# A change to a kernel

A Trainium2 kernel in raw Bass. Each change is traced through the code before it is run; then its result is given, and at the end why.

## The kernel

This version passes the check below. Parts that the changes do not touch are left out, as marked.

~~~python
from contextlib import ExitStack
import concourse.bass as bass
from concourse import mybir
F32 = mybir.dt.float32
BF16 = mybir.dt.bfloat16
I32 = mybir.dt.int32
U8 = mybir.dt.uint8
ALU = mybir.AluOpType
ACT = mybir.ActivationFunctionType
AX = mybir.AxisListType.X
P = 128
NEG = -1.0e30
EPS = 1e-5
HG = 4
Q_PARTS = (0, 0, 1, 1, 0, 2)
K_PARTS = (0, 1, 0, 1, 2, 0)
MX_BANKS, ST_BANKS, PV_BANKS = (0, 1, 2), (3, 4, 5), (6, 7)
def program(nc, x, ctxt, mask, Wq, bq, Wk, bk, Wv, bv, Wo, bo, W_cross, shift_w, gate,
            xWq, xWk, xWv, xWo, w_gate, w_up, w_down, out):
    B, S, D = x.shape
    S2 = ctxt.shape[1]
    H, HD = W_cross.shape[0], W_cross.shape[1]
    MS = shift_w.shape[1]
    HID = w_gate.shape[0]
    KT = D // P
    HT = HID // P
    CH = 512
    J = CH // P
    G = B * H // HG
    GB = H // HG
    HP = P // HD
    SK = 96
    R = len(Q_PARTS) * HD
# ... lines 34 to 38 left out
    assert (D, HD, S, S2 <= SK, HG * VW, NCH) == (256, 16, 1024, True, P, 2 * B)
    def dram(name, shape, dt):
        return nc.dram_tensor(name, shape, dt, kind="Internal").ap()
    qk3 = dram("qk3", (2, 3, G, HG * HD, S), BF16)
# ... lines 43 to 52 stand in the diff
    mv = mask.rearrange("b (h j p) k -> (b h) p j k", j=J, p=P)
    root = ExitStack()
    with root:
        scope = [root]
        def sb(name, shape, dt=F32):
            return scope[0].enter_context(nc.sbuf_tensor(name, shape, dt))
        def sem(name):
            return scope[0].enter_context(nc.semaphore(name))
        bank = [root.enter_context(nc.psum_tensor(f"bank{i}", [P, 512], F32)) for i in range(8)]
# ... lines 62 to 83 left out
        with ExitStack() as st:
# ... lines 85 to 122 left out
            s_k = sem("w_k")
# ... lines 124 to 129 stand in the diff
            jobs = []
            def turned(src, dst, nk, no):
# ... lines 132 to 151 left out
            def _(sp):
# ... lines 153 to 155 left out
                with nc.allow_non_contiguous_dma(reason="biases on partitions, a few hundred words"):
                    sp.dma_start(bq_c[:], cols(bq)).then_inc(s_in, 16)
                    sp.dma_start(qkb[:, 1, :], cols(bk)).then_inc(s_in, 16)
                    for t in range(KT):
                        hs = slice(t * HP, (t + 1) * HP)
                        sp.dma_start(sw[:, t, :], shift_w[hs, None, :].to_broadcast([HP, HD, MS])).then_inc(s_in, 16)
                        sp.dma_start(gt[:, t:t + 1],
                                     gate[hs].rearrange("(h a b) -> h a b", a=1, b=1).to_broadcast([HP, HD, 1])).then_inc(s_in, 16)
                sp.dma_start(bv_b[:], bv.rearrange("(a n) -> a n", a=1).to_broadcast([P, D])).then_inc(s_in, 16)
                sp.dma_start(bo_b[:], bo.rearrange("(a n) -> a n", a=1).to_broadcast([P, D])).then_inc(s_in, 16)
                sp.dma_start(xwq[:], xWq.rearrange("(t p) n -> p t n", p=P)).then_inc(s_in, 16)
                sp.dma_start(xwo[:], xWo.rearrange("(t p) n -> p t n", p=P)).then_inc(s_in, 16)
                for dst, src in ((ig, w_gate), (iu, w_up), (idn, w_down), (xwk, xWk), (xwv, xWv)):
                    sp.dma_start(dst[:], src.rearrange("(t p) n -> p t n", p=P)).then_inc(s_in2, 16)
                sp.dma_start(cn[:], ctxt.rearrange("b s d -> s b d")).then_inc(s_in2, 16)
                sp.wait_ge(s_k, 3 * KT)
# ... lines 172 to 178 stand in the diff
                    sp.dma_start(xvs[b * GB:(b + 1) * GB].rearrange("g k c -> k g c"),
                                 vx[:, b].rearrange("k h c -> k (h c)").rearrange("k (g c) -> k g c", g=GB)).then_inc(s_out, 16)
# ... lines 181 to 186 stand in the diff
                nc.gpsimd.memset(ident[:], 0.0).then_inc(s_g, 1)
# ... lines 188 to 291 left out
            def _(t_):
# ... lines 293 to 331 left out
                for b in range(B):
                    for k in range(KT):
                        m = nc.tensor.matmul(bank[(N_XK + b) % NB][0:S2, 0:D], c_t[:, k, b, :], xwv[:, k, :],
# ... lines 335 to 340 stand in the diff
                chunk(b, 1, True)
            chunk(B - 1, 0, True)
            chunk(B - 1, 1, False)
        def moments(v, s_sum, c, src, stat, mom, ve):
            for j in range(J):
                nc.vector.bn_stats(stat[:, j], src[:, j]).then_inc(s_sum, 1)
# ... lines 347 to 358 left out
        with ExitStack() as st:
# ... lines 360 to 364 left out
            rstd = sb("a_rstd", [P, 2, J])
            xn = sb("a_xn", [P, 2, J, D])
            xnt = sb("a_xnt", [P, 2, KT, CH])
            parts = sb("a_parts", [P, 2, 4, 3, CH], BF16)
            rest = sb("a_rest", [P, 4, CH])
            vst = sb("a_vst", [P, 2, J, H, VW])
            ld = [sem(f"a_ld{u}") for u in range(2)]
# ... lines 372 to 381 left out
            so = [sem(f"a_so{u}") for u in range(2)]
# ... lines 383 to 402 left out
                def chunk(b, u, more, load):
                    c = 2 * b + u
                    for n in range(4):
                        sp.wait_ge(s_lo, 4 + 4 * c + n + 1)
                        sp.dma_start(
                            qk3[n // 2, :, bass.ds(b * GB + 2 * (n % 2), 2), :, u * CH:(u + 1) * CH]
                            .rearrange("c g r t -> (g r) c t"),
                            parts[:, u, n]).then_inc(so[u], 16)
                    sp.wait_ge(s_ve, 2 + 2 * c + 2)
                    for j in range(J):
                        sp.dma_start(
                            vs[bass.ds(b * GB, GB), (u * J + j) * P:(u * J + j + 1) * P, :].rearrange("g p c -> p g c"),
                            vst[:, u, j].rearrange("p h c -> p (h c)").rearrange("p (g c) -> p g c", g=GB)).then_inc(vo[u], 16)
                    if load:
                        sp.wait_ge(s_xn, 2 * J + J * c + J)
                        sp.dma_start(xin[:, u], xv[bass.ds(c + 2, 1)].rearrange("a p j d -> (a p) j d")).then_inc(ld[u], 16)
# ... lines 419 to 428 left out
            def _(v):
# ... lines 430 to 449 left out
                def chunk(b, u, more):
                    c = 2 * b + u
                    nb, nu = b + u, 1 - u
# ... lines 453 to 474 left out
            def _(g):
                def power(b, u):
                    c = 2 * b + u
                    g.wait_ge(s_sum, NSUM * (c + 1))
                    g.wait_ge(s_xn, J * c + J)
                    nc.gpsimd.tensor_tensor(rstd[:, u], ve[:, u], mhalf[:], ALU.pow).then_inc(s_pow, 1)
# ... lines 481 to 485 left out
                def chunk(b, u, more):
                    low(b, u, 0)
                    low(b, u, 1)
                    if more:
                        power(b + u, 1 - u)
                    low(b, u, 2)
                    low(b, u, 3)
# ... lines 493 to 503 left out
                def chunk(b, u, more):
                    c = 2 * b + u
                    a.wait_ge(so[u], 64 * (b + 1))
                    for n in range(4):
                        a.wait_ge(s_qk, 4 * c + n + 1)
                        nc.scalar.activation(parts[:, u, n, 0], bank[QKB[n]][:], ACT.Identity,
                                             bias=qkb[:, n // 2, n % 2:n % 2 + 1]).then_inc(s_hi, 1)
                    if more:
                        turned(b + u, 1 - u)
# ... lines 513 to 516 left out
            def _(t):
# ... lines 518 to 535 left out
                def chunk(b, u, more):
                    c = 2 * b + u
                    t.wait_ge(s_xt, 2 + 2 * c + 2)
                    for n in range(4):
                        t.wait_ge(s_r, 4 * c + n + 1)
                        w_ = (wq_t, wk_t)[n // 2]
                        for k in range(KT):
                            m = nc.tensor.matmul(bank[QKB[n]][:], w_[:, k, (n % 2) * P:(n % 2 + 1) * P],
                                                 xnt[:, u, k], start=(k == 0), stop=(k == KT - 1))
                        m.then_inc(s_qk, 1)
                    values(b, u, 0)
                    if more:
                        turn(b + u, 1 - u)
                    values(b, u, 1)
# ... lines 550 to 556 stand in the diff
            NPS = 12
            mx_units = []
            for half in range(2):
# ... lines 560 to 568 left out
            n_half = sum(1 for m in mx_units if m[0] == 0)
            st_units, sets = [], []
            for half in range(2):
                kts = range(4 * half + 4) if causal else range(1)
                for kt in kts:
# ... lines 574 to 578 left out
                    st_units += [(half, kt, h, hb, q0, n, diag) for h in range(0, HG, hb)]
                    sets.append((half, kt, first, len(st_units), kt == kts[0], kt == kts[-1], q0, n, hb))
# ... lines 581 to 600 stand in the diff
                scope[0] = st
                stq = sb(name + "stq", [P, GB, 2, HG, 512], BF16)
                stk = sb(name + "stk", [P, GB, HG, KW], BF16)
                va = sb(name + "va", [KP, GB, NKT, HG * VW])
                prob = sb(name + "prob", [KP, NPS, 512])
                u_ = sb(name + "u", [P, 2, S])
# ... lines 607 to 613 stand in the diff
                s_mxf = sem(name + "s_mxf")
# ... lines 615 to 636 stand in the diff
                    sp.sem_inc(s_ex, 3)
                    sp.sem_inc(s_pv, NPS)
                    sp.sem_inc(s_u, 2)
                    for i in range(2):
# ... lines 641 to 654 stand in the diff
                    def maxima(b, i, c):
# ... lines 656 to 681 stand in the diff
                @block.gpsimd
                def _(g):
                    barrier(g, stage)
                @block.vector
                def _(v):
                    nc.vector.memset(stk[R:RM], -1.0).then_inc(s_set, 1)
                    def item(b, i, n):
                        g = b * GB + i
                        kind, m = ring[n]
# ... lines 691 to 697 stand in the diff
                                                src[:, 0:hb * w].rearrange("p (h w) -> p h w", h=hb),
                                                AX, ALU.max).then_inc(s_mxe, 1)
                        if m == n_half - 1 or m == len(mx_units) - 1:
                            parts_of_max(g, half, n)
                    def parts_of_max(g, c, n):
                        v.wait_ge(s_mxe, 3 + g * NMX + n + 1)
# ... lines 704 to 708 left out
                            m = mxv[:]
# ... lines 710 to 722 stand in the diff
                def _(a):
                    def outputs(b, i, c):
                        g = b * GB + i
                        if c == 0:
                            a.wait_ge(us[i % 2], 16 * (2 * b + i // 2 + 1))
# ... lines 728 to 734 stand in the diff
                            a.wait_ge(s_pv, g * NST + reused(u, NST, NPS))
                            nc.scalar.activation(prob[:, u % NPS, 0:hb * n], bank[ST_BANKS[u % 3]][0:KP, 0:hb * n],
                                                 ACT.Exp).then_inc(s_ex, 1)
                            if u == min(half_end[0] + LAG + 2, NST - 2):
                                outputs(b, i, 0)
                        outputs(b, i, 1)
                    steps(a, step)
                    barrier(a, stage)
                @block.tensor
                def _(t):
                    def item(b, i, n):
                        g = b * GB + i
                        kind, m = ring[n]
                        dst = bank[MX_BANKS[n % 3]]
# ... lines 749 to 756 left out
                        half, k, r, h0, hb, k0, w, diag = mx_units[m]
# ... lines 758 to 772 left out
                    def scores(b, i, u):
# ... lines 774 to 780 stand in the diff
                        for h in range(hb):
                            mm = nc.tensor.matmul(dst[0:KP, h * n:(h + 1) * n],
                                                  stk[0:RM, i, h0 + h, kt * KP:(kt + 1) * KP],
# ... lines 784 to 793 left out
                    def products(b, i, s):
                        g = b * GB + i
                        half, kt, first, end, fresh, last, q0, n, hb = sets[s]
                        if fresh:
                            t.wait_ge(s_u, 2 * g + half + 1)
                        t.wait_ge(s_ex, 3 + g * NST + end)
                        for h in range(HG):
                            mm = nc.tensor.matmul(bank[PV_BANKS[half]][h * VW:(h + 1) * VW, q0:512],
                                                  va[:, i, kt, h * VW:(h + 1) * VW],
                                                  prob[:, (first + h // hb) % NPS, (h % hb) * n:(h % hb + 1) * n],
# ... lines 804 to 829 stand in the diff
            stat = sb("c_stat", [P, 2, J, 6])
            mom = sb("c_mom", [P, 2, 6, J])
            ve = sb("c_ve", [P, 2, J])
            rstd = sb("c_rstd", [P, 2, J])
            allm = sb("c_allm", [P, 2, J])
            live = sb("c_live", [P, 2, J])
            meff = sb("c_meff", [P, 2, J, SK], BF16)
            xn = sb("c_xn", [P, 2, J, D])
            xnt = sb("c_xnt", [P, 2, KT, CH])
            parts = sb("c_parts", [P, 2, KT, 3, CH], BF16)
# ... lines 840 to 845 stand in the diff
            s_op = sem("c_op")
            s_x1 = sem("c_x1_")
            x1o = [sem(f"c_x1o{u}") for u in range(2)]
# ... lines 849 to 854 stand in the diff
            s_mts = sem("c_mts")
# ... lines 856 to 861 left out
            s_m = sem("c_m")
# ... lines 863 to 868 stand in the diff
                for s_, n in ((s_on, 2), (s_op, 4), (s_x1, 2), (s_me, 4), (s_xn, 8), (s_mtp, 2), (s_mts, 1),
                              (s_tr, 4), (s_xt, 2), (s_q, 4), (s_r, 2), (s_lo, 2)):
                    sp.sem_inc(s_, n)
# ... lines 872 to 895 stand in the diff
                    sp.dma_start(mts[bass.ds(b * GB, GB), :, u * CH:(u + 1) * CH].rearrange("g k t -> k g t"),
# ... lines 897 to 920 stand in the diff
                def power(b, u):
                    c = 2 * b + u
                    g.wait_ge(s_sum, NSUM * (c + 1))
                    g.wait_ge(s_xn, J * c + J)
                    nc.gpsimd.tensor_tensor(rstd[:, u], ve[:, u], mhalf[:], ALU.pow).then_inc(s_pow, 1)
                def low(b, u, n):
                    c = 2 * b + u
                    g.wait_ge(s_m, 2 * c + n + 1)
                    nc.gpsimd.tensor_tensor(parts[:, u, n, 2], rest[:, n], parts[:, u, n, 1],
# ... lines 930 to 941 stand in the diff
            @block.vector
# ... lines 943 to 958 stand in the diff
                def sums(b, u):
# ... lines 960 to 962 left out
                    for w in range(2):
                        v.wait_ge(s_op, 4 + 2 * c + w + 1)
# ... lines 965 to 968 left out
                    moments(v, s_sum, c, x1[:, u], stat[:, u], mom[:, u], ve[:, u])
# ... lines 970 to 977 stand in the diff
                                                ALU.subtract, ALU.mult).then_inc(s_xn, 1)
                def split(b, u, n):
# ... lines 980 to 982 left out
                    nc.vector.scalar_tensor_tensor(rest[:, n], bank[QB[n]][:], SCALE,
                                                   parts[:, u, n, 0], ALU.mult, ALU.subtract).then_inc(s_r, 1)
                    v.wait_ge(s_r, 2 + 2 * c + n + 1)
                    nc.vector.tensor_copy(parts[:, u, n, 1], rest[:, n]).then_inc(s_m, 1)
# ... lines 987 to 1001 stand in the diff
                barrier(v, 4)
            @block.scalar
            def _(a):
                def turned(b, u):
# ... lines 1006 to 1012 left out
# ... lines 1013 to 1019 stand in the diff
                    if more:
                        turned(b + u, 1 - u)
# ... lines 1022 to 1025 left out
            def _(t):
# ... lines 1027 to 1052 left out
                def chunk(b, u, more):
                    c = 2 * b + u
                    if more:
                        project(b + u, 1 - u)
                    t.wait_ge(s_xt, 2 + 2 * c + 2)
                    for n in range(KT):
                        t.wait_ge(s_r, 2 * c + n + 1)
                        for k in range(KT):
                            mm = nc.tensor.matmul(bank[QB[n]][:], xwq[:, k, n * P:(n + 1) * P], xnt[:, u, k],
                                                  start=(k == 0), stop=(k == KT - 1))
                        mm.then_inc(s_q, 1)
                    if more:
                        turn(b + u, 1 - u)
                project(0, 0)
# ... lines 1067 to 1077 stand in the diff
            stat = sb("e_stat", [P, 2, J, 6])
            mom = sb("e_mom", [P, 2, 6, J])
            ve = sb("e_ve", [P, 2, J])
            rstd = sb("e_rstd", [P, 2, J])
            xn = sb("e_xn", [P, 2, J, D])
            xnt = sb("e_xnt", [P, 2, KT, CH])
# ... lines 1084 to 1089 stand in the diff
            s_x2 = sem("e_x2_")
# ... lines 1091 to 1104 left out
            def _(sp):
                for s_, n in ((s_on, 2), (s_op, 4), (s_xn, 8), (s_tr, 4), (s_xt, 2), (s_gu, 12), (s_sg, 2),
                              (s_h, 2), (s_y, 2), (s_yo, 4)):
                    sp.sem_inc(s_, n)
                for u in range(2):
# ... lines 1110 to 1135 stand in the diff
            @block.gpsimd
# ... lines 1137 to 1144 stand in the diff
                    g.wait_ge(s_sum, NSUM * (c + 1))
                    g.wait_ge(s_xn, J * c + J)
# ... lines 1147 to 1163 stand in the diff
                        v.wait_ge(s_op, 4 + 2 * c + w + 1)
# ... lines 1165 to 1169 left out
                def normalise(b, u):
# ... lines 1171 to 1173 left out
                    for j in range(J):
                        nc.vector.tensor_scalar(xn[:, u, j], x2[:, u, j], mom[:, u, 0, j:j + 1], rstd[:, u, j:j + 1],
                                                ALU.subtract, ALU.mult).then_inc(s_xn, 1)
                def hidden(b, u, h):
# ... lines 1178 to 1181 left out
                    nc.vector.tensor_tensor(ht[:, h], bank[5 + 2 * (h % 2)][:], sg[:, h % 2], ALU.mult).then_inc(s_h, 1)
                def chunk(b, u, more):
# ... lines 1184 to 1191 stand in the diff
                        sums(nb, nu)
# ... lines 1193 to 1198 left out
                    for w in range(2):
                        v.wait_ge(s_y, 2 + 2 * c + w + 1)
# ... lines 1201 to 1207 stand in the diff
                barrier(v, 6)
# ... lines 1209 to 1216 left out
                def chunk(b, u, more):
                    c = 2 * b + u
                    for h in range(HT):
                        a.wait_ge(s_gu, 2 * HT + HT * c + h + 1)
                        a.wait_ge(s_h, HT * c + h + 1)
                        nc.scalar.activation(sg[:, h % 2], bank[4 + 2 * (h % 2)][:], ACT.Silu).then_inc(s_sg, 1)
                    if more:
                        turned(b + u, 1 - u)
# ... lines 1225 to 1269 left out
                def chunk(b, u, more):
                    c = 2 * b + u
                    t.wait_ge(s_xt, 2 + 2 * c + 2)
                    gate_up(b, u, 0)
                    gate_up(b, u, 1)
                    if more:
                        project(b + u, 1 - u)
                    for h in range(2, HT):
                        gate_up(b, u, h)
                    if more:
                        turn(b + u, 1 - u)
                    down(b, u, more)
# ... lines 1282 to 1289 left out
def kernel(**inputs):
# ... lines 1291 to 1295 left out
    for name in _INS:
        a = np.ascontiguousarray(inputs[name])
        arrays[name] = a
        args.append(nc.dram_tensor(name, a.shape, mybir.dt.from_np(a.dtype), kind="ExternalInput").ap())
# ... lines 1300 to 1303 left out
~~~

## The check

Each version is built for the chip and then run in the instruction-level simulator with its race detector on. The run must end, and the outputs must be finite and agree with the reference within bounds. A version can fail by a data race, a semaphore race, a deadlock, NaN or inf, wrong values, a read of memory that it has not written, or a refusal by the build. The simulator fills memory that was never written with NaN and refuses most reads of bytes that still belong to an earlier tile.

## Change 1, to the kernel above

~~~diff
--- before.py
+++ after.py
@@ -43,10 +43,13 @@
     vs = dram("vs", (G, S, HG * VW), F32)
     od = dram("od", (G, HG, 2, HD, S), F32)
     x1s = dram("x1s", (NCH, P, J, D), F32)
-    xq3 = dram("xq3", (3, G, HG * HD, S), BF16)
-    xk3 = dram("xk3", (3, G, HG * HD, SK), BF16)
+    xqs = dram("xqs", (R, G * HG, S), BF16)
+    xk3 = dram("xk3", (3, G * HG, HD, SK), BF16)
+    xks = dram("xks", (R, G * HG, SK), BF16)
     xvs = dram("xvs", (G, SK, HG * VW), F32)
     mts = dram("mts", (G, SK, S), BF16)
+    rdn = dram("rdn", (G * HG, S), F32)
+    rdn2 = dram("rdn2", (G * HG, S), F32)
     od2 = dram("od2", (G, HG, 2, HD, S), F32)
     xv = x.rearrange("b (h j p) d -> (b h) p j d", j=J, p=P)
     ov = out.rearrange("b (h j p) d -> (b h) p j d", j=J, p=P)
@@ -124,6 +127,7 @@
             s_kh = sem("w_kh")
             s_vx = sem("w_vx")
             s_out = sem("w_out")
+            s_stk = sem("w_stk")
             def cols(a):
                 return a.rearrange("(t p) -> p t", p=P)
             N_IN, N_IN2 = 5 + 2 + 2 * KT + 4, 8
@@ -172,7 +176,7 @@
                 for t in range(KT):
                     for b in range(B):
                         sp.dma_start(
-                            xk3[:, b * GB + 2 * t:b * GB + 2 * t + 2].rearrange("c g r k -> (g r) c k"),
+                            xk3[:, b * H + HP * t:b * H + HP * (t + 1)].rearrange("c h r k -> (h r) c k"),
                             k3[:, t, :, b, :]).then_inc(s_out, 16)
                 sp.wait_ge(s_vx, 1 + B)
                 for b in range(B):
@@ -181,6 +185,10 @@
                 sp.wait_ge(s_in, 16 * N_IN)
                 sp.wait_ge(s_in2, 16 * 6)
                 sp.wait_ge(s_out, 16 * (KT * B + B))
+                for slot, part in enumerate(K_PARTS):
+                    sp.dma_start(xks[HD * slot:HD * (slot + 1)],
+                                 xk3[part].rearrange("h r k -> r h k")).then_inc(s_stk, 16)
+                sp.wait_ge(s_stk, 16 * len(K_PARTS))
                 barrier(sp, 1)
             @block.gpsimd
             def _(g):
@@ -335,6 +343,8 @@
                                              start=(k == 0), stop=(k == KT - 1))
                     m.then_inc(s_t, 1)
                 barrier(t_, 1)
+        def again(b):
+            return not (isinstance(b, int) and b == B - 1)
         def sweep(eng, chunk):
             with eng.Fori(0, B - 1) as b:
                 chunk(b, 0, True)
@@ -550,7 +560,7 @@
                 turn(0, 0)
                 sweep(t, chunk)
                 barrier(t, 2)
-        def attention(stage, name, causal, q_src, k_src, v_src, m_src, o_dst):
+        def attention(stage, name, causal, ahead, load_qk, n_qk, v_src, m_src, o_dst):
             KW = S if causal else SK
             KP = P if causal else SK
             NKT = S // P if causal else 1
@@ -581,20 +591,23 @@
             NST = len(st_units)
             half_end = [max(s[3] for s in sets if s[0] == h) for h in range(2)]
             ring = [("m", i) for i in range(len(mx_units))]
-            ring.insert(min(n_half + 3, len(ring)), ("t", 0))
+            ring.insert(min(n_half + 6, len(ring)), ("t", 0))
             ring.append(("t", 1))
             NMX = len(ring)
             NC = 3 if causal else 2
             LAG = 3
+            LATE = 2 if causal else 0
             def reused(u, count, slots):
                 last = max(w for w in range(count) if w % slots == u % slots) if u < slots else None
                 return slots - count + last + 1 if u < slots else u + 1
-            plan, at = [("r", NMX - 1, 0)], 0
+            plan, at = [], 0
             for u in range(NST):
                 plan.append(("s", u))
                 plan += [("p", s) for s, x in enumerate(sets) if x[3] - 1 == u - LAG]
-                upto = (u + 1) * (NMX - 1) // NST
-                plan += [("r", n, 1) for n in range(at, upto)]
+                if u == LATE:
+                    plan.append(("r", NMX - 1, ahead - 1))
+                upto = max(0, u - LATE + 1) * (NMX - 1) // (NST - LATE)
+                plan += [("r", n, ahead) for n in range(at, upto)]
                 at = upto
             plan += [("p", s) for s, x in enumerate(sets) if x[3] - 1 > NST - 1 - LAG]
             with ExitStack() as st:
@@ -607,7 +620,7 @@
                 pm = sb(name + "pm", [P, 3, HG, 4])
                 mxv = sb(name + "mxv", [P, HG * 4])
                 mt = sb(name + "mt", [P, 2, 2, HG * 4], BF16)
-                mrow = sb(name + "mrow", [2 * HG * 4, 2, P], BF16)
+                mrow = sb(name + "mrow", [2 * HG * 4, 2, 2, P], BF16)
                 mk = None if causal else sb(name + "mk", [SK, GB, S], BF16)
                 ld = [sem(f"{name}ld{i}") for i in range(GB)]
                 s_set = sem(name + "s_set")
@@ -615,22 +628,22 @@
                 s_mxe = sem(name + "s_mxe")
                 s_cmb = sem(name + "s_cmb")
                 s_mt = sem(name + "s_mt")
-                md = [sem(f"{name}md{i}") for i in range(2)]
+                md = [[sem(f"{name}md{i}{c}") for c in range(2)] for i in range(2)]
                 s_st = sem(name + "s_st")
                 s_ex = sem(name + "s_ex")
                 s_pv = sem(name + "s_pv")
                 s_u = sem(name + "s_u")
                 us = [sem(f"{name}us{i}") for i in range(2)]
-                NLD = 2 * len(Q_PARTS) + len(K_PARTS) + 1 + (0 if causal else 1)
+                NLD = n_qk + 1 + (0 if causal else 1)
                 block = st.enter_context(nc.Block())
                 def steps(eng, step):
                     with eng.Fori(0, B - 1) as b:
                         for i in range(GB):
-                            step(b, i, True)
+                            step(b, i, GB)
                     for i in range(GB):
-                        step(B - 1, i, i < GB - 1)
-                def after(b, i):
-                    return (b + 1, 0) if i == GB - 1 else (b, i + 1)
+                        step(B - 1, i, GB - 1 - i)
+                def after(b, i, n):
+                    return b + (i + n) // GB, (i + n) % GB
                 @block.sync
                 def _(sp):
                     sp.sem_inc(s_mxe, 3)
@@ -641,14 +654,7 @@
                         sp.sem_inc(us[i], 16)
                     def load(b, i):
                         g = b * GB + i
-                        for slot, part in enumerate(Q_PARTS):
-                            for c in range(2):
-                                sp.dma_start(stq[HD * slot:HD * (slot + 1), i, c],
-                                             q_src[part, bass.ds(g, 1), :, c * 512:(c + 1) * 512]
-                                             .rearrange("a (h r) t -> (a r) h t", h=HG)).then_inc(ld[i], 16)
-                        for slot, part in enumerate(K_PARTS):
-                            sp.dma_start(stk[HD * slot:HD * (slot + 1), i],
-                                         k_src[part, bass.ds(g, 1)].rearrange("a (h r) t -> (a r) h t", h=HG)).then_inc(ld[i], 16)
+                        load_qk(sp, g, stq[:, i], stk[:, i], ld[i])
                         sp.dma_start(va[:, i], v_src[bass.ds(g, 1)].rearrange("a (n p) c -> (a p) n c", p=KP)).then_inc(ld[i], 16)
                         if m_src is not None:
                             sp.dma_start(mk[:, i], m_src[bass.ds(g, 1)].rearrange("a k t -> (a k) t")).then_inc(ld[i], 16)
@@ -656,26 +662,26 @@
                         sp.wait_ge(s_mxe, 3 + (b * GB + i) * NMX + ring.index(("t", c)) + 1)
                         for t in range(2):
                             sp.dma_start(stq[R + t:R + t + 1, i, c].rearrange("a h q -> a (h q)"),
-                                         mrow[16 * t:16 * (t + 1), c]).then_inc(md[c], 16)
-                    for i in range(GB):
+                                         mrow[16 * t:16 * (t + 1), i % 2, c]).then_inc(md[i % 2][c], 16)
+                    for i in range(GB - 1):
                         load(0, i)
-                    maxima(0, 0, 0)
-                    def step(b, i, more, again):
+                    for i in range(ahead):
+                        maxima(0, i, 0)
+                        if i < ahead - 1:
+                            maxima(0, i, 1)
+                    def step(b, i, left):
                         g = b * GB + i
-                        maxima(b, i, 1)
-                        if more:
-                            maxima(*after(b, i), 0)
+                        if left >= ahead - 1:
+                            maxima(*after(b, i, ahead - 1), 1)
+                        if left >= GB - 1:
+                            sp.wait_ge(s_pv, NPS + g * NST)
+                            load(*after(b, i, GB - 1))
+                        if left >= ahead:
+                            maxima(*after(b, i, ahead), 0)
                         sp.wait_ge(s_u, 2 + 2 * g + 2)
                         sp.dma_start(o_dst[bass.ds(g, 1)].rearrange("a h w r t -> (a h w r) t"),
                                      u_[:, i % 2]).then_inc(us[i % 2], 16)
-                        if again:
-                            sp.wait_ge(s_pv, NPS + (g + 1) * NST)
-                            load(b + 1, i)
-                    with sp.Fori(0, B - 1) as b:
-                        for i in range(GB):
-                            step(b, i, True, True)
-                    for i in range(GB):
-                        step(B - 1, i, i < GB - 1, False)
+                    steps(sp, step)
                     for i in range(2):
                         sp.wait_ge(us[i], 16 * (G // 2 + 1))
                     barrier(sp, stage)
@@ -691,7 +697,7 @@
                         src = bank[MX_BANKS[n % 3]]
                         v.wait_ge(s_mxf, g * NMX + n + 1)
                         if kind == "t":
-                            nc.vector.tensor_copy(mrow[:, m], src[0:32, 0:P // 2].bitcast(BF16)).then_inc(s_mxe, 1)
+                            nc.vector.tensor_copy(mrow[:, i % 2, m], src[0:32, 0:P // 2].bitcast(BF16)).then_inc(s_mxe, 1)
                             return
                         half, k, r, h0, hb, _, w, _ = mx_units[m]
                         nc.vector.tensor_reduce(pm[:, k, h0:h0 + hb, r],
@@ -710,13 +716,14 @@
                         nc.vector.tensor_copy(mt[:, c, 0], m).then_inc(s_cmb, 1)
                         v.wait_ge(s_cmb, NC * g + (NC if c else 1))
                         nc.vector.tensor_tensor(mt[:, c, 1], m, mt[:, c, 0], ALU.subtract).then_inc(s_mt, 1)
-                    def step(b, i, more):
-                        item(b, i, NMX - 1)
-                        if more:
+                    def step(b, i, left):
+                        if left >= ahead - 1:
+                            item(*after(b, i, ahead - 1), NMX - 1)
+                        if left >= ahead:
                             for n in range(NMX - 1):
-                                item(*after(b, i), n)
-                    for n in range(NMX - 1):
-                        item(0, 0, n)
+                                item(*after(b, i, ahead), n)
+                    for n in range(ahead * NMX - 1):
+                        item(0, n // NMX, n % NMX)
                     steps(v, step)
                     barrier(v, stage)
                 @block.scalar
@@ -728,7 +735,7 @@
                         a.wait_ge(s_pv, NPS + g * NST + half_end[c])
                         nc.scalar.activation(u_[:, i % 2, c * 512:(c + 1) * 512], bank[PV_BANKS[c]][:],
                                              ACT.Identity).then_inc(s_u, 1)
-                    def step(b, i, more):
+                    def step(b, i, left):
                         g = b * GB + i
                         for u, (half, kt, h0, hb, q0, n, diag) in enumerate(st_units):
                             a.wait_ge(s_st, g * NST + u + 1)
@@ -774,7 +781,7 @@
                         g = b * GB + i
                         half, kt, h0, hb, q0, n, diag = st_units[u]
                         if u == 0 or u == half_end[0]:
-                            t.wait_ge(md[half], 32 * (g + 1))
+                            t.wait_ge(md[i % 2][half], 32 * (2 * b + i // 2 + 1))
                         t.wait_ge(s_ex, g * NST + reused(u, NST, 3))
                         dst = bank[ST_BANKS[u % 3]]
                         q = half * 512 + q0
@@ -804,26 +811,44 @@
                                                   start=fresh, stop=last)
                             if h % hb == hb - 1:
                                 mm.then_inc(s_pv, 1)
-                    def step(b, i, more):
+                    def step(b, i, left):
                         for what in plan:
                             if what[0] == "s":
                                 scores(b, i, what[1])
                             elif what[0] == "p":
                                 products(b, i, what[1])
-                            elif not what[2]:
-                                item(b, i, what[1])
-                            elif more:
-                                item(*after(b, i), what[1])
+                            elif left >= what[2]:
+                                item(*after(b, i, what[2]), what[1])
                     t.wait_ge(s_set, 1)
-                    for n in range(NMX - 1):
-                        item(0, 0, n)
+                    for n in range(ahead * NMX - 1):
+                        item(0, n // NMX, n % NMX)
                     steps(t, step)
                     barrier(t, stage)
-        attention(3, "self_", True, qk3[0], qk3[1], vs, None, od)
+        def load_self(sp, g, stq, stk, ld):
+            for slot, part in enumerate(Q_PARTS):
+                for c in range(2):
+                    sp.dma_start(stq[HD * slot:HD * (slot + 1), c],
+                                 qk3[0, part, bass.ds(g, 1), :, c * 512:(c + 1) * 512]
+                                 .rearrange("a (h r) t -> (a r) h t", h=HG)).then_inc(ld, 16)
+            for slot, part in enumerate(K_PARTS):
+                sp.dma_start(stk[HD * slot:HD * (slot + 1)],
+                             qk3[1, part, bass.ds(g, 1)].rearrange("a (h r) t -> (a r) h t", h=HG)).then_inc(ld, 16)
+        def load_cross(sp, g, stq, stk, ld):
+            for c in range(2):
+                sp.dma_start(stq[0:R, c], xqs[:, bass.ds(g * HG, HG), c * 512:(c + 1) * 512]).then_inc(ld, 16)
+            sp.dma_start(stk[0:R], xks[:, bass.ds(g * HG, HG)]).then_inc(ld, 16)
+        attention(3, "self_", True, 1, load_self, 2 * len(Q_PARTS) + len(K_PARTS), vs, None, od)
+        def chunk_loads(sp, o_src, r_src, b, u, oin, din, ld):
+            for k in range(KT):
+                sp.dma_start(oin[:, u, k], o_src[bass.ds(b * GB + 2 * k, 2), :, 0, :, u * CH:(u + 1) * CH]
+                             .rearrange("g h r t -> (g h) r t")).then_inc(ld, 16)
+                sp.dma_start(din[:, u, k], r_src[bass.ds(b * H + HP * k, HP), None, u * CH:(u + 1) * CH]
+                             .to_broadcast([HP, HD, CH])).then_inc(ld, 16)
         with ExitStack() as st:
             scope[0] = st
             oin = sb("c_oin", [P, 2, KT, CH])
             din = sb("c_din", [P, 2, KT, CH])
+            den = sb("c_den", [P, CH])
             xin = sb("c_xin", [P, 2, J, D])
             min_ = sb("c_min", [P, 2, J, S2], U8)
             x1 = sb("c_x1", [P, 2, J, D])
@@ -840,6 +865,7 @@
             rest = sb("c_rest", [P, KT, CH])
             mtr = sb("c_mtr", [SK, 2, CH], BF16)
             ld = [sem(f"c_ld{u}") for u in range(2)]
+            s_den = sem("c_den_")
             s_rd = sem("c_rd")
             s_on = sem("c_on")
             s_xb = sem("c_xb")
@@ -849,6 +875,7 @@
             s_sum = sem("c_sum")
             s_pow = sem("c_pow")
             s_all = sem("c_all")
+            s_sc = sem("c_sc")
             s_me = sem("c_me")
             s_xn = sem("c_xn_")
             s_mtp = sem("c_mtp")
@@ -863,6 +890,7 @@
             s_lo = sem("c_lo")
             so = [sem(f"c_so{u}") for u in range(2)]
             OB, TB, QB, MB = (0, 1), (2, 3), (4, 5), 6
+            NSO = 16 * KT * len(Q_PARTS)
             block = st.enter_context(nc.Block())
             @block.sync
             def _(sp):
@@ -872,24 +900,23 @@
                 for u in range(2):
                     sp.sem_inc(x1o[u], 16)
                     sp.sem_inc(mo[u], 64)
-                    sp.sem_inc(so[u], 32)
+                    sp.sem_inc(so[u], NSO)
                 def load(b, u):
                     c = 2 * b + u
-                    for k in range(KT):
-                        for w, dst in ((0, oin), (1, din)):
-                            sp.dma_start(dst[:, u, k],
-                                         od[bass.ds(b * GB + 2 * k, 2), :, w, :, u * CH:(u + 1) * CH]
-                                         .rearrange("g h r t -> (g h) r t")).then_inc(ld[u], 16)
+                    chunk_loads(sp, od, rdn, b, u, oin, din, ld[u])
                     sp.dma_start(xin[:, u], xv[bass.ds(c, 1)].rearrange("a p j d -> (a p) j d")).then_inc(ld[u], 16)
                     sp.dma_start(min_[:, u], mv[bass.ds(c, 1)].rearrange("a p j k -> (a p) j k")).then_inc(ld[u], 16)
+                sp.dma_start(den[:], od[:, :, 1, 0].rearrange("g h (c t) -> (g h) c t", c=2)).then_inc(s_den, 16)
+                sp.wait_ge(s_rd, 1)
+                sp.dma_start(rdn.rearrange("h (c t) -> (h c) t", c=2), den[:]).then_inc(s_den, 16)
+                sp.wait_ge(s_den, 32)
                 load(0, 0)
                 load(0, 1)
-                def chunk(b, u, again):
+                def chunk(b, u, more):
                     c = 2 * b + u
                     sp.wait_ge(s_x1, 2 + 2 * c + 2)
                     sp.dma_start(x1s[bass.ds(c, 1)].rearrange("a p j d -> (a p) j d"), x1[:, u]).then_inc(x1o[u], 16)
-                    if again:
-                        sp.wait_ge(s_on, 2 + c + 1)
+                    if again(b):
                         sp.wait_ge(s_me, 4 + 4 * c + 4)
                         load(b + 1, u)
                     sp.wait_ge(s_mts, 1 + c + 1)
@@ -897,24 +924,20 @@
                                  mtr[:, u:u + 1].to_broadcast([SK, GB, CH])).then_inc(mo[u], 64)
                     for n in range(KT):
                         sp.wait_ge(s_lo, 2 + 2 * c + n + 1)
-                        sp.dma_start(xq3[:, bass.ds(b * GB + 2 * n, 2), :, u * CH:(u + 1) * CH]
-                                     .rearrange("c g r t -> (g r) c t"), parts[:, u, n]).then_inc(so[u], 16)
-                with sp.Fori(0, B - 1) as b:
-                    chunk(b, 0, True)
-                    chunk(b, 1, True)
-                chunk(B - 1, 0, False)
-                chunk(B - 1, 1, False)
+                        for slot, part in enumerate(Q_PARTS):
+                            sp.dma_start(xqs[HD * slot:HD * (slot + 1), bass.ds(b * H + HP * n, HP), u * CH:(u + 1) * CH]
+                                         .rearrange("r h t -> h r t"), parts[:, u, n, part]).then_inc(so[u], 16)
+                sweep(sp, chunk)
                 for u in range(2):
                     sp.wait_ge(x1o[u], 16 * (B + 1))
                     sp.wait_ge(mo[u], 64 * (B + 1))
-                    sp.wait_ge(so[u], 32 * (B + 1))
+                    sp.wait_ge(so[u], NSO * (B + 1))
                 barrier(sp, 4)
             @block.gpsimd
             def _(g):
                 def quotients(b, u):
                     c = 2 * b + u
-                    g.wait_ge(s_rd, c + 1)
-                    g.wait_ge(s_op, 2 * c + 2)
+                    g.wait_ge(ld[u], 96 * (b + 1))
                     nc.gpsimd.tensor_tensor(oin[:, u], oin[:, u], din[:, u], ALU.mult).then_inc(s_on, 1)
                     nc.gpsimd.tensor_tensor(xin[:, u], xin[:, u], bo_b[:, None, :].to_broadcast([P, J, D]),
                                             ALU.add).then_inc(s_xb, 1)
@@ -930,12 +953,13 @@
                                             ALU.subtract).then_inc(s_lo, 1)
                 def chunk(b, u, more):
                     if more:
-                        quotients(b + u, 1 - u)
+                        power(b + u, 1 - u)
                     low(b, u, 0)
-                    if more:
-                        power(b + u, 1 - u)
                     low(b, u, 1)
+                    if again(b):
+                        quotients(b + 1, u)
                 quotients(0, 0)
+                quotients(0, 1)
                 power(0, 0)
                 sweep(g, chunk)
                 barrier(g, 4)
@@ -943,16 +967,16 @@
             def _(v):
                 for u in range(2):
                     nc.vector.memset(meff[:, u, :, S2:SK], 1.0)
-                def invert(b, u):
+                v.wait_ge(s_den, 16)
+                nc.vector.reciprocal(den[:], den[:]).then_inc(s_rd, 1)
+                def masks(b, u):
+                    c = 2 * b + u
                     v.wait_ge(ld[u], 96 * (b + 1))
-                    nc.vector.reciprocal(din[:, u], din[:, u]).then_inc(s_rd, 1)
-                def masks(b, u):
-                    c = 2 * b + u
                     v.wait_ge(s_mtp, c + 1)
                     nc.vector.tensor_reduce(allm[:, u], min_[:, u], AX, ALU.min).then_inc(s_all, 1)
-                    v.wait_ge(s_all, 3 * c + 1)
+                    v.wait_ge(s_all, 2 * c + 1)
                     nc.vector.tensor_scalar(live[:, u], allm[:, u], -1.0, 1.0, ALU.mult, ALU.add).then_inc(s_all, 1)
-                    v.wait_ge(s_all, 3 * c + 2)
+                    v.wait_ge(s_all, 2 * c + 2)
                     for j in range(J):
                         nc.vector.tensor_scalar(meff[:, u, j, 0:S2], min_[:, u, j], live[:, u, j:j + 1], None,
                                                 ALU.mult).then_inc(s_me, 1)
@@ -970,8 +994,8 @@
                 def normalise(b, u):
                     c = 2 * b + u
                     v.wait_ge(s_pow, c + 1)
-                    nc.vector.tensor_tensor(rstd[:, u], rstd[:, u], live[:, u], ALU.mult).then_inc(s_all, 1)
-                    v.wait_ge(s_all, 3 * c + 3)
+                    nc.vector.tensor_tensor(rstd[:, u], rstd[:, u], live[:, u], ALU.mult).then_inc(s_sc, 1)
+                    v.wait_ge(s_sc, c + 1)
                     v.wait_ge(s_tr, 2 * c + 2)
                     for j in range(J):
                         nc.vector.tensor_scalar(xn[:, u, j], x1[:, u, j], mom[:, u, 0, j:j + 1], rstd[:, u, j:j + 1],
@@ -987,15 +1011,15 @@
                 def chunk(b, u, more):
                     nb, nu = b + u, 1 - u
                     if more:
-                        invert(nb, nu)
-                        masks(nb, nu)
                         sums(nb, nu)
                     split(b, u, 0)
                     if more:
                         normalise(nb, nu)
                     split(b, u, 1)
-                invert(0, 0)
+                    if again(b):
+                        masks(b + 1, u)
                 masks(0, 0)
+                masks(0, 1)
                 sums(0, 0)
                 normalise(0, 0)
                 sweep(v, chunk)
@@ -1013,7 +1037,7 @@
                     nc.scalar.activation(mtr[:, u], bank[MB][0:SK, 0:CH // 2].bitcast(BF16), ACT.Identity).then_inc(s_mts, 1)
                 def chunk(b, u, more):
                     c = 2 * b + u
-                    a.wait_ge(so[u], 32 * (b + 1))
+                    a.wait_ge(so[u], NSO * (b + 1))
                     for n in range(KT):
                         a.wait_ge(s_q, 4 + 2 * c + n + 1)
                         nc.scalar.activation(parts[:, u, n, 0], bank[QB[n]][:], ACT.Identity, scale=SCALE).then_inc(s_hi, 1)
@@ -1067,11 +1091,12 @@
                 turn(0, 0)
                 sweep(t, chunk)
                 barrier(t, 4)
-        attention(5, "cross_", False, xq3, xk3, xvs, mts, od2)
+        attention(5, "cross_", False, 2, load_cross, 3, xvs, mts, od2)
         with ExitStack() as st:
             scope[0] = st
             oin = sb("e_oin", [P, 2, KT, CH])
             din = sb("e_din", [P, 2, KT, CH])
+            den = sb("e_den", [P, CH])
             xin = sb("e_xin", [P, 2, J, D])
             x2 = sb("e_x2", [P, 2, J, D])
             yo = sb("e_yo", [P, 2, J, D])
@@ -1084,6 +1109,7 @@
             sg = sb("e_sg", [P, 2, CH])
             ht = sb("e_ht", [P, HT, CH])
             ld = [sem(f"e_ld{u}") for u in range(2)]
+            s_den = sem("e_den_")
             s_rd = sem("e_rd")
             s_on = sem("e_on")
             s_op = sem("e_op")
@@ -1110,26 +1136,22 @@
                     sp.sem_inc(yd[u], 16)
                 def load(b, u):
                     c = 2 * b + u
-                    for k in range(KT):
-                        for w, dst in ((0, oin), (1, din)):
-                            sp.dma_start(dst[:, u, k],
-                                         od2[bass.ds(b * GB + 2 * k, 2), :, w, :, u * CH:(u + 1) * CH]
-                                         .rearrange("g h r t -> (g h) r t")).then_inc(ld[u], 16)
+                    chunk_loads(sp, od2, rdn2, b, u, oin, din, ld[u])
                     sp.dma_start(xin[:, u], x1s[bass.ds(c, 1)].rearrange("a p j d -> (a p) j d")).then_inc(ld[u], 16)
+                sp.dma_start(den[:], od2[:, :, 1, 0].rearrange("g h (c t) -> (g h) c t", c=2)).then_inc(s_den, 16)
+                sp.wait_ge(s_rd, 1)
+                sp.dma_start(rdn2.rearrange("h (c t) -> (h c) t", c=2), den[:]).then_inc(s_den, 16)
+                sp.wait_ge(s_den, 32)
                 load(0, 0)
                 load(0, 1)
-                def chunk(b, u, again):
-                    c = 2 * b + u
-                    if again:
+                def chunk(b, u, more):
+                    c = 2 * b + u
+                    if again(b):
                         sp.wait_ge(s_x2, 2 * c + 2)
                         load(b + 1, u)
                     sp.wait_ge(s_yo, 4 + 2 * c + 2)
                     sp.dma_start(ov[bass.ds(c, 1)].rearrange("a p j d -> (a p) j d"), yo[:, u]).then_inc(yd[u], 16)
-                with sp.Fori(0, B - 1) as b:
-                    chunk(b, 0, True)
-                    chunk(b, 1, True)
-                chunk(B - 1, 0, False)
-                chunk(B - 1, 1, False)
+                sweep(sp, chunk)
                 for u in range(2):
                     sp.wait_ge(yd[u], 16 * (B + 1))
                 barrier(sp, 6)
@@ -1137,8 +1159,7 @@
             def _(g):
                 def quotients(b, u):
                     c = 2 * b + u
-                    g.wait_ge(s_rd, c + 1)
-                    g.wait_ge(s_op, 2 * c + 2)
+                    g.wait_ge(ld[u], 80 * (b + 1))
                     nc.gpsimd.tensor_tensor(oin[:, u], oin[:, u], din[:, u], ALU.mult).then_inc(s_on, 1)
                 def power(b, u):
                     c = 2 * b + u
@@ -1147,17 +1168,16 @@
                     nc.gpsimd.tensor_tensor(rstd[:, u], ve[:, u], mhalf[:], ALU.pow).then_inc(s_pow, 1)
                 def chunk(b, u, more):
                     if more:
-                        quotients(b + u, 1 - u)
                         power(b + u, 1 - u)
+                    if again(b):
+                        quotients(b + 1, u)
                 quotients(0, 0)
+                quotients(0, 1)
                 power(0, 0)
                 sweep(g, chunk)
                 barrier(g, 6)
             @block.vector
             def _(v):
-                def invert(b, u):
-                    v.wait_ge(ld[u], 80 * (b + 1))
-                    nc.vector.reciprocal(din[:, u], din[:, u]).then_inc(s_rd, 1)
                 def sums(b, u):
                     c = 2 * b + u
                     for w in range(2):
@@ -1184,8 +1204,6 @@
                     c = 2 * b + u
                     nb, nu = b + u, 1 - u
                     hidden(b, u, 0)
-                    if more:
-                        invert(nb, nu)
                     hidden(b, u, 1)
                     hidden(b, u, 2)
                     if more:
@@ -1201,7 +1219,8 @@
                         nc.vector.tensor_tensor(yo[:, u, 2 * w:2 * w + 2].rearrange("p j d -> p (j d)"), bank[OB[w]][:],
                                                 x2[:, u, 2 * w:2 * w + 2].rearrange("p j d -> p (j d)"),
                                                 ALU.add).then_inc(s_yo, 1)
-                invert(0, 0)
+                v.wait_ge(s_den, 16)
+                nc.vector.reciprocal(den[:], den[:]).then_inc(s_rd, 1)
                 sums(0, 0)
                 normalise(0, 0)
                 sweep(v, chunk)
~~~

### Trace

1. Hunks in order.
 - DRAM: `xqs`, `xks`, `rdn`, `rdn2` are new; `xk3` becomes per head.
 - Stage 1: new `xk3` store, then six DRAM copies on `s_stk`.
 - `again(b)` is new.
 - Attention: parameters `ahead`, `load_qk`, `n_qk`; `t0` moves to `n_half + 6`; `LATE`; a new `plan`; `mrow` gains a slot dimension; `md` becomes 2x2; `left` replaces `more`.
 - `sync`: load runs three items ahead.
 - Stages 4 and 6: `den` is inverted once and broadcast through `rdn`/`rdn2`; `quotients` and `masks` run two chunks ahead; `s_sc` is new; `so` counts by `NSO`.

2. Stage 1. D=256 and HD=16 give H=16, GB=4, HP=8, KT=2, R=96. `xk3[:, b*16+8t : +8]` as `(h r) c k` is [128,3,96], matching `k3[:, t, :, b, :]`. The wait `s_out >= 16*(KT*B+B)` precedes the six copies, which the DMA page of the Trainium skill requires, since issue order does not order DMAs. Each copy is [16, 16B, 96] on both sides. The six increments make 96 and are awaited before `barrier(sp, 1)`, so `xks` is fully written before stage 5.

3. Query path. `xqs[16*slot.., 8 heads, 512]` as `h r t` is [8,16,512] against `parts[:, u, n, part]` [128,512]. Partition 16h+r meets head h, row r. The removed `oin` loads used the same pair of forms, 8x16x512 into 128x512. `load_cross` reads [96,4,512] into `stq[0:R, c]`, and heads g*4..g*4+3 match b*16+8n+h. Slots follow `Q_PARTS` and `K_PARTS`.

4. `so`: NSO = 16*2*6 = 192. It starts at 192, ACT waits 192*(b+1), each chunk adds 12 DMAs = 192, and the end value is 192*(B+1). These agree. All three parts are ready at `s_lo`, because `low` waits for `s_m`, which follows `s_hi`.

5. Load counts. Self: 12+6+1 = 19 = NLD. Cross: 2+1+1+1 = 5 = NLD. `chunk_loads` issues 4, plus 2 = 96 in stage 4, plus 1 = 80 in stage 6.

6. Does the load three items ahead overwrite live data? Step g waits `s_pv >= 12 + g*NST`, so items up to g-1 are finished, and item g+3 takes slot (g-1)%4. At g=0 the starting 12 satisfies it and slot 3 is unused. A middle step b, i=1 loads (b+1, 0). In the last batch `left` is 3,2,1,0, so only i=0 loads, giving item 3. Every item is loaded exactly once. PE needs item g+ahead during step g; for ahead=2 that load was issued in sync step g-1, after only item g-2 had to finish. No cycle.

7. PE order against vector order. For self, LATE=2: `upto` is 0 at u=0 and u=1; at u=2 the plan adds `("r", NMX-1, 0)` and then starts item g+1. At u=NST-1 `upto` is NMX-1. For cross, NST comes to 8 if units are one head by 512 columns; the plan puts t1 of g+1 at u=0, then all of g+2 but its last. The prologue runs ahead*NMX-1 items on both engines. Both queues therefore visit ring items in global order, with equal `left` conditions. The bank wait in lines 749-756 is left out; its linear g*NMX numbering is not altered by the diff.

8. Can the maxima deadlock?
 - Self: PE needs `md[..][0]` of g at u=0, issued by sync in step g-1 once t0(g) is out, which the plan of step g-1 emits. t1(g) comes at u=2, before the half-1 scores that need it.
 - Cross: prologue serves (0,c0), (0,c1), (1,c0); step 0 serves (1,c1), whose transpose PE issues at u=0 of step 0. In the last batch, i=3 has left=0 on all engines, so nothing is asked for.

9. Is `mrow[:, i % 2, m]` rewritten while its DMA reads it, or can `md` be met by the wrong DMA? The previous holder is g-2. For cross, t0(g) is emitted in PE step g-2 near u=7, after PE waited for `md[..][0]` of g-2 at u=0. t1(g) is emitted in step g-1, after half 1 of g-2 waited at `half_end[0]`. The vector copy waits `s_mxf` from that transpose, so it inherits the DMA's completion, and the later `md` increment is issued only after that copy. For self, PE's waits for g-2 are earlier still. Thresholds 32*(2b+i//2+1) give 32, 32, 64, 64 in the first batch, two DMAs each. Both hazards are closed.

10. `stq[R+t]` against old scores: with ahead=2 the slot's former item is g-2 for c=0 and g-3 for c=1. The `s_pv` wait of the same or preceding step covers both; in the tail the `s_u` waits do.

11. `den`. `od[:, :, 1, 0]` is row 0 of the denominators, shaped (16B, 2, 512), and fills [128,512] exactly when B=4. B is not printed, so a size risk remains. Values: 16, then `s_rd`=1, then the store, then 32. The vector wait for 16 cannot be met by the second DMA, which needs `s_rd` first. `rdn` is read only after 32. The broadcast [8,16,512] puts head h on partitions 16h..16h+15, as the numerators lie.

12. Removed waits in stage 4. Does load(b+1,u) still wait for readers of `oin` and `din`? `s_x1 >= 2+2c+2` follows `s_op` of c, which follows projection and thus `s_on` of c. `xin` is consumed by the same `x1`. `min_` is covered by `s_me >= 4+4c+4`. `quotients` waits `ld` 96*(b+1), so it inherits all this and the dropped `s_op` wait is redundant.

13. `masks(b+1,u)` waits `s_mtp >= c+3`, which is chunk c's mask transpose, done by PE before its chunk c. `live[:, u]` was last read by normalise(c), which waits `s_sc` c+1 for that read to complete. `s_all` now counts two per chunk: 1,2 then 3,4 then 5,6. `s_sc` is c+1. `again` is false only for the integer B-1, so no quotient or mask exceeds the loads.

14. Stage 4 queues: power(c+1) needs sums(c+1), which needs quotients(c+1), run in chunk c-1. Load(c+2) is issued before sync waits for `s_lo` of c. No cycle. Stage 6: the vector's own `ld` wait vanished, but `s_op` descends from `s_on`, which GpSimd raises after `ld` reaches 80*(b+1), so `xin` has landed. Load(c+2) waits `s_x2`, and `s_yo` of c does not need quotients(c+2).

15. Legality: `reciprocal` is fp32 in place in SBUF; GpSimd touches only SBUF. Growth is 2 KiB for `den` and 512 bytes for `mrow`.

16. Forecast: no fault follows from the printed lines. The riskiest new access is the `mrow` slot reuse with `ahead` 2, closed by `t.wait_ge(md[i % 2][half], 32 * (2 * b + i // 2 + 1))` preceding the later transpose. The remaining risk is the batch size behind `den` and left-out waits. A pass is expected.

Verdict before the run: it passes the check (chance of passing: 82 in 100).

### Result

The version passed the check.

## Why change 1 passed

A near version failed with a data race:

~~~text
RaceCondition: Single-core race (core 0)
WRITE(cross_mrow) without proper synchronization with prior op READ(cross_mrow) that updates cross_md0 to 16, but this WRITE only waited on cross_md0 >= 0. The prior op is SDMA packets on HWDGE queue of SP (qSPDynamicHW) engines 0,1,2,3,4,5,6,7,8,9,10,11,12,13,14,15 (#672 on engine 0).
Prior Instruction I-8353 :  SP DMACopy wait:S[cross_s_mxe]>=11 out=[dt.bfloat16@cross_stq_set+1572864:[[16384, 1], [128, 16], [1, 128]]] in=[dt.bfloat16@cross_mrow_set:[[256, 16], [1, 1], [1, 128]]] queue=qSPDynamicHW mode=Copy oob_is_err=True cce_op=AluOpType.bypass single_packet=False ant_dge_precooked=False  update:S[cross_md0]+=16
[cut]
~~~

From that version to this one (the hunks that bear on the fault; one other is left out):

~~~diff
--- before.py
+++ after.py
@@ -621,5 +621,5 @@
                 mxv = sb(name + "mxv", [P, HG * 4])
                 mt = sb(name + "mt", [P, 2, 2, HG * 4], BF16)
-                mrow = sb(name + "mrow", [2 * HG * 4, 2, P], BF16)
+                mrow = sb(name + "mrow", [2 * HG * 4, 2, 2, P], BF16)
                 mk = None if causal else sb(name + "mk", [SK, GB, S], BF16)
                 ld = [sem(f"{name}ld{i}") for i in range(GB)]
@@ -629,5 +629,5 @@
                 s_cmb = sem(name + "s_cmb")
                 s_mt = sem(name + "s_mt")
-                md = [sem(f"{name}md{i}") for i in range(2)]
+                md = [[sem(f"{name}md{i}{c}") for c in range(2)] for i in range(2)]
                 s_st = sem(name + "s_st")
                 s_ex = sem(name + "s_ex")
@@ -663,5 +663,5 @@
                         for t in range(2):
                             sp.dma_start(stq[R + t:R + t + 1, i, c].rearrange("a h q -> a (h q)"),
-                                         mrow[16 * t:16 * (t + 1), c]).then_inc(md[c], 16)
+                                         mrow[16 * t:16 * (t + 1), i % 2, c]).then_inc(md[i % 2][c], 16)
                     for i in range(GB - 1):
                         load(0, i)
@@ -698,5 +698,5 @@
                         v.wait_ge(s_mxf, g * NMX + n + 1)
                         if kind == "t":
-                            nc.vector.tensor_copy(mrow[:, m], src[0:32, 0:P // 2].bitcast(BF16)).then_inc(s_mxe, 1)
+                            nc.vector.tensor_copy(mrow[:, i % 2, m], src[0:32, 0:P // 2].bitcast(BF16)).then_inc(s_mxe, 1)
                             return
                         half, k, r, h0, hb, _, w, _ = mx_units[m]
@@ -782,5 +782,5 @@
                         half, kt, h0, hb, q0, n, diag = st_units[u]
                         if u == 0 or u == half_end[0]:
-                            t.wait_ge(md[half], 32 * (g + 1))
+                            t.wait_ge(md[i % 2][half], 32 * (2 * b + i // 2 + 1))
                         t.wait_ge(s_ex, g * NST + reused(u, NST, 3))
                         dst = bank[ST_BANKS[u % 3]]
~~~

The riskiest point is the cross stage with `ahead` 2. Its prologue, `for n in range(ahead * NMX - 1)`, produces the c=0 maxima row of item 0 and then that of item 1 before PE has waited on any `md`.

In the near version both go to `mrow[:, m]`, and the first PE wait on `md` is in `scores` of item 0. The message shows this: the `cross_mrow` write had waited only on `cross_md0 >= 0`, not on the 16 to which the DMA that read the row raises it. The pair is likely item 0's c=0 DMA and item 1's copy.

Here `mrow[:, i % 2, m]` gives item 1 its own slot. Slot 0, c=0 is next written for item 2, whose transpose follows `t.wait_ge(md[i % 2][half], 32 * (2 * b + i // 2 + 1))` at u=0 of step 0. The copy inherits that through `s_mxf`. For c=1, item 2's transpose is in step 1, after item 0's wait at `half_end[0]`.

The split `md` keeps two items' increments apart. The DMA page says that only the full count shows landed data, and that DMAs in flight on one semaphore can fill each other's part of the count. The deciding rule is that page's completion rule plus the printed queue order.

On a chip. No chip run of this version is shown, and a pass in the simulator leaves that open.

The trace in hindsight. The forecast was right. Step 9 decided it: it names the holder two items back and the PE waits before each reuse. It never says that a single slot would fail in the prologue, which the near run shows. The pass settles step 11's doubt: [128, 512] for `den` needs 32B rows to be 128, so B is 4. Step 7's NST of 8 for cross and its bank wait, the PE order of the mask transpose in step 13, and the projection chain in steps 12 and 14 rested on left-out lines.

To carry over. When a change makes a producer run one item further ahead, walk the prologue and check that every staging buffer read by a DMA has a slot for each item in flight and, where a wait counts only one item's DMAs, a semaphore for each, with a completion wait before the first reuse.
